# A change to a kernel

A Trainium2 kernel in Tile for eight cores. Each change is traced through the code before it is run; then its result is given, and at the end why.

## The inputs

From the reference program:

~~~python
kernel_name = 'mk_sandwich_d2_jaxref_r8_121982'
~~~

The reference program's inputs, by name, type and shape, before any split over the cores:

~~~text
L0_attn_X: bfloat16 [2, 1024, 128]
L0_attn_W_qkv: bfloat16 [128, 3072]
L0_attn_W_out: bfloat16 [1024, 128]
L0_ffn_norm_weight: bfloat16 [128]
L0_ffn_router_w: bfloat16 [8, 128]
L0_ffn_sw1: bfloat16 [128, 512]
L0_ffn_sb1: bfloat16 [512]
L0_ffn_sw2: bfloat16 [512, 128]
L0_ffn_sb2: bfloat16 [128]
L0_ffn_ew1: bfloat16 [8, 128, 512]
L0_ffn_eb1: bfloat16 [8, 512]
L0_ffn_ew2: bfloat16 [8, 512, 128]
L0_ffn_eb2: bfloat16 [8, 128]
L1_attn_Wq: bfloat16 [2048, 128]
L1_attn_Wk: bfloat16 [2048, 128]
L1_attn_Wv: bfloat16 [2048, 128]
L1_attn_Wo: bfloat16 [128, 2048]
L1_attn_lambda_q1: bfloat16 [8, 128]
L1_attn_lambda_k1: bfloat16 [8, 128]
L1_attn_lambda_q2: bfloat16 [8, 128]
L1_attn_lambda_k2: bfloat16 [8, 128]
L1_attn_rms_scale: bfloat16 [256]
L1_ffn_w1_w: bfloat16 [512, 128]
L1_ffn_w1_s: bfloat16 [512]
L1_ffn_w2_w: bfloat16 [512, 128]
L1_ffn_w2_s: bfloat16 [512]
L1_ffn_h1_w: bfloat16 [512, 512]
L1_ffn_h1_s: bfloat16 [512]
L1_ffn_h2_w: bfloat16 [512, 512]
L1_ffn_h2_s: bfloat16 [512]
L1_ffn_w3_w: bfloat16 [128, 512]
L1_ffn_w3_s: bfloat16 [128]
~~~

## The kernel

This version passes the check below. Parts that the changes do not touch are left out, as marked.

~~~python
import math
import concourse.bass as bass
from concourse import mybir
from concourse.masks import make_identity
AF = mybir.ActivationFunctionType
ALU = mybir.AluOpType
AX = mybir.AxisListType.X
ENG = mybir.EngineType
BF, F16, F32, I32, U32 = (
    mybir.dt.bfloat16,
    mybir.dt.float16,
    mybir.dt.float32,
    mybir.dt.int32,
    mybir.dt.uint32,
# ... lines 15 to 33 left out
def kernel(tc, ins, outs):
    nc = tc.nc
    V, S, G, T = nc.vector, nc.scalar, nc.gpsimd, nc.tensor
    out = outs[0]
    with (
        tc.tile_pool(name="cst", bufs=1) as cst,
        tc.tile_pool(name="ps", bufs=1, space=bass.MemoryType.PSUM) as ps,
    ):
        cur = {}
        def ptile(tag, shape, dt=F32):
            return ps.tile(shape, dt, name="ps" + tag, tag=tag, bufs=2 if tag == "S" else 1)
        def wk(shape, dt, name, **kw):
            return cur["wk"].tile(shape, dt, name=name, **kw)
        def st(shape, dt, name, **kw):
            return cur["st"].tile(shape, dt, name=name, **kw)
# ... lines 49 to 59 left out
        G.memset(rows[:], 0.0)
# ... lines 61 to 82 left out
        for r0, n, src in layout:
            nc.sync.dma_start(out=rows[r0 : r0 + n, :], in_=src)
# ... lines 85 to 110 left out
        G.memset(ones32[:], 1.0)
        bd = cst.tile([128, 128], F32, name="bd")
        G.memset(bd[:], 0.0)
        G.memset(bd[0:64, 0:64], 1.0)
        G.memset(bd[64:128, 64:128], 1.0)
        mhalf = cst.tile([128, 8], F32, name="mhalf")
        G.memset(mhalf[:], -0.5)
        onesb = cst.tile([128, 1], BF, name="onesb")
        G.memset(onesb[:], 1.0)
        iota = cst.tile([128, 8], F32, name="iota")
        for e in range(8):
            G.memset(iota[:, e : e + 1], float(e))
        cbt = [cst.tile([128, 9], F32, name="cbt%d" % r) for r in range(2)]
        for r in range(2):
            G.memset(cbt[r][:, 8:9], 1.0)
        idb = cst.tile([128, 128], BF, name="idb")
        idh = cst.tile([128, 128], F16, name="idh")
        V.tensor_copy(idb[:], id32[:])
        V.tensor_copy(idh[:], id32[:])
        ident = {F32: id32, BF: idb, F16: idh}
# ... lines 131 to 136 left out
        fi = cst.tile([1, 1], I32, name="fi")
        w1T = cst.tile([128, 512], BF, name="w1T")
        w2T = cst.tile([128, 512], BF, name="w2T")
        h1T = cst.tile([128, 4, 512], BF, name="h1T")
# ... lines 141 to 146 stand in the diff
                    if not held.get(t):
                        held[t] = True
                        return t
                yield
        def rel(t):
            held[t] = False
        def rest(n):
            for _ in range(n):
                yield
        def step(side):
            for g in list(side):
                try:
                    next(g)
                except StopIteration:
                    side.remove(g)
        def drain(side):
            while side:
                step(side)
        def run(g):
            res = None
            while True:
                try:
                    next(g)
                except StopIteration as e:
                    return e.value
        anchor = [None]
        def delay(inst):
            if anchor[0] is not None:
                tc.add_manual_dep(inst.ins, anchor[0].ins.name, mybir.DependencyInfo(mybir.DependencyClass.NoSync, mybir.DependencyReason.DATA), reason="exchange latency")
        def exchange(dst, src, pattern, kind):
            with tc.collective(replica_groups=GROUPS, shared_outs=[dst[:]], sems=1) as cc:
                (recv,) = cc.sems
                inc = cc.remote_dma_broadcast_einops(dst[:], src, remote_sem=recv, **{kind: pattern})
                cc.wait_inc(recv, inc, acquire=[dst[:]])
        def network(safe):
# ... lines 182 to 185 left out
            def guard():
                sq = wk([128, 384], BF, "sq", bufs=1)
                acc = wk([128, 2], F32, "sqacc")
                S.activation(sq[:], W[:], AF.Square, accum_out=acc[:, 0:1])
                S.activation(sq[:, 0:128], Wo0[:], AF.Square, accum_out=acc[:, 1:2])
                pg = ptile("E", [128, 2, 128])
# ... lines 192 to 194 left out
                gr = wk([128, 2, 128], BF, "gr", bufs=1)
                V.tensor_tensor(out=gr[:], in0=pg[:], in1=bd[:].unsqueeze(1).to_broadcast([128, 2, 128]), op=ALU.mult)
                pf = ptile("B", [128, 2])
                T.matmul(pf[:], lhsT=ones32[:], rhs=acc[:], start=True, stop=True)
                pm = ptile("O", [128, 2, 128])
# ... lines 200 to 202 left out
                m = wk([128, 128], F32, "gm", bufs=1)
                S.copy(m[:], pm[:, 0, :])
                f2 = wk([128, 2], F32, "f2")
                V.tensor_scalar(out=f2[:], in0=pf[:], scalar1=1e17, scalar2=1.0, op0=ALU.min, op1=ALU.max)
                f1 = wk([128, 1], F32, "f1")
                V.tensor_tensor(out=f1[:], in0=f2[:, 0:1], in1=f2[:, 1:2], op=ALU.mult)
                V.tensor_scalar(out=gF[:], in0=f1[:], scalar1=F16_LIMIT, scalar2=0.0, op0=ALU.is_lt, op1=ALU.add)
                yield
                rs = wk([128, 1], F32, "grs")
                pr = wk([128, 128], F32, "gpr", bufs=1)
                V.scalar_tensor_tensor(out=pr[:], in0=pm[:, 1, :], scalar=1.0, in1=m[:], op0=ALU.mult, op1=ALU.mult, accum_out=rs[:])
                pt = ptile("B", [128, 2])
                T.matmul(pt[:, 0:1], lhsT=bd[:], rhs=rs[:], start=True, stop=True)
                lim = (L0_LIMIT / (SC0 * 128.0)) ** 4
                yield
                V.tensor_scalar(out=gam[:], in0=pt[:, 0:1], scalar1=lim, scalar2=gF[:], op0=ALU.is_lt, op1=ALU.mult)
            if safe:
                Wd = st([128, 384], F32, "W32")
                V.tensor_copy(Wd[:], W[:])
                Wod = st([128, 128], F32, "Wo32")
# ... lines 223 to 225 left out
            mv0 = [st([128, 8, 2], F32, "mv0", tag="mv0%d" % b) for b in range(2)]
            hT, KT, QT, Va = [], [], [], []
            for b in range(2):
                t = "s" if safe else "%d" % b
                hT.append(None)
                KT.append(None)
                QT.append(None)
                Va.append(None)
            def alloc0(b):
                t = "s" if safe else "%d" % b
                hT[b] = st([128, 8, 128], D0, "hT", tag="hT" + t)
                KT[b] = st([128, 8, 128], D0, "KT", tag="KT" + t)
                QT[b] = st([128, 8, 128], D0, "QT", tag="QT" + t)
                Va[b] = st([128, 8, 2, 65], D0, "Va", tag="Va" + t)
                G.memset(Va[b][:, :, :, 64:65], 1.0)
            xc = [st([128, 128], F32, "xc", tag="xc%d" % b) for b in range(2)]
            mu = [st([128, 2], F32, "mu", tag="mu%d" % b) for b in range(2)]
            def scaled(o, i, g, eng):
                if safe:
                    V.tensor_copy(o, i)
                elif eng == "v":
                    V.tensor_scalar(out=o, in0=i, scalar1=g, scalar2=0.0, op0=ALU.mult, op1=ALU.add)
                else:
                    S.activation(o, i, AF.Copy, scale=g)
            def norm0(b, half, fast):
# ... lines 251 to 253 left out
                rs = wk([128, 4], F32, "rs0", bufs=2)
# ... lines 255 to 259 left out
                V.tensor_scalar(out=ve[:], in0=mv0[b][:, sl, 1], scalar1=1e-5, scalar2=0.0, op0=ALU.add, op1=ALU.add)
                G.tensor_tensor(out=rs[:], in0=ve[:], in1=mhalf[:, 0:4], op=ALU.pow)
                return rs
            def apply0(b, half, rs, act):
                h = wk([128, 4, 128], D0, "h0", tag="h0" + sfx, bufs=2)
                nm = wk([128, 4], F32, "nm0", bufs=2)
# ... lines 266 to 268 left out
                for i in range(4):
                    c = 4 * half + i
                    if act and i >= 2:
                        S.activation(h[:, i, :], x[b][:, c, :], AF.Identity, scale=rs[:, i : i + 1], bias=nm[:, i : i + 1])
# ... lines 273 to 275 left out
            def flip0(b, half, h, tag, eng):
                pt = ptile(tag, [128, 4, 128], D0)
                for i in range(4):
                    T.transpose(pt[:, i, :], h[:, i, :], ident[D0][:])
                o = hT[b][:, 4 * half : 4 * half + 4, :]
                if eng == "v":
                    V.tensor_copy(o, pt[:])
                else:
                    S.copy(o, pt[:])
            def proj(b, i, half, dst, g, tag, eng):
                pk = ptile(tag, [128, 4, 128])
                T.matmul(pk[:], lhsT=Wd[:, i:384:3], rhs=hT[b][:, 4 * half : 4 * half + 4, :], start=True, stop=True)
                scaled(dst[:, 4 * half : 4 * half + 4, :], pk[:], g, eng)
# ... lines 289 to 293 left out
            def own(b):
                V.tensor_copy(mu[b][:], mv0[b][:, bass.ds(pid, 1), :].rearrange("p a f -> p (a f)"))
                V.tensor_scalar(out=xc[b][:], in0=x[b][:, bass.ds(pid, 1), :].rearrange("p a f -> p (a f)"), scalar1=mu[b][:, 0:1], scalar2=0.0, op0=ALU.subtract, op1=ALU.add)
            def head(b):
# ... lines 298 to 307 left out
                flip0(b, 0, h0, "A", "v")
                h1 = apply0(b, 1, rs[1], not safe)
                next(gg, None)
                proj(b, 1, 0, KT[b], gF[:], "O", "v")
                proj(b, 0, 0, QT[b], gam[:], "E", "s")
                flip0(b, 1, h1, "B", "v")
                proj(b, 1, 1, KT[b], gF[:], "A", "s")
                vproj(b, 0, "O", "v")
                vproj(b, 1, "E", "v")
            def head_late(b):
                alloc0(b)
                for half in range(2):
                    rs = norm0(b, half, False)
# ... lines 321 to 337 stand in the diff
                own(b)
            def safe_probs(score, scale):
                s = ptile("S", [128, 2, 512])
                for n in range(2):
# ... lines 342 to 345 left out
                V.tensor_scalar(out=nm[:], in0=m[:], scalar1=-scale, scalar2=0.0, op0=ALU.mult, op1=ALU.add)
                e = wk([128, 8, 128], F32, "e")
                S.activation(e[:].rearrange("p a b -> p (a b)"), s[:].rearrange("p a b -> p (a b)"), AF.Exp, scale=scale, bias=nm[:])
                pT = wk([128, 8, 128], F32, "pT")
                for n in range(2):
                    pt = ptile("A", [128, 4, 128])
                    for c in range(4):
                        T.transpose(pt[:, c, :], e[:, 4 * n + c, :], id32[:])
                    V.tensor_copy(pT[:, 4 * n : 4 * n + 4, :], pt[:])
                return pT
            snd, rcv = [None, None], [None, None]
            def send_tile(b):
                snd[b] = st([128, 8, 128], D0, "snd", tag="snds" if safe else "snd%d" % b)
            def normalize(Os):
                On = wk([128, 4, 128], D0, "On", tag="On" + sfx)
                rl = wk([128, 2, 4], F32, "rl0")
                for j in range(2):
                    V.reciprocal(rl[:, j, :], Os[j][:, :, 64])
                for j in range(2):
# ... lines 365 to 371 stand in the diff
                OT = wk([128, 4, 128], D0, "OT", tag="OT" + sfx)
# ... lines 373 to 379 stand in the diff
                if qh == 0:
                    send_tile(b)
                V.tensor_copy(snd[b][:, 4 * qh : 4 * qh + 4, :], po[:])
                rel(t)
                if qh == 1:
                    rcv[b] = st([128, 8, 128], D0, "rcv", tag="rcvs" if safe else "rcv%d" % b)
                    exchange(rcv[b], snd[b][:], "R p S f -> S p R f", "rearrange")
            def l0_safe(b):
                for qh in range(2):
                    Os = [ptile("OE"[j], [128, 4, 65]) for j in range(2)]
# ... lines 390 to 395 left out
                    run(post0(b, qh, normalize(Os)))
            var = [None, None]
            def advance(b, o, eps, dt, name):
                s6 = wk([128, 6], F32, "as6")
                V.bn_stats(s6[:], o)
                junk = wk([128, 128], F32, "junk", bufs=1)
# ... lines 402 to 406 left out
                V.tensor_scalar(out=ve[:], in0=mv[:, 1:2], scalar1=1e-5, scalar2=0.0, op0=ALU.add, op1=ALU.add)
                r = wk([128, 1], F32, "ar")
                G.tensor_tensor(out=r[:], in0=ve[:], in1=mhalf[:, 0:1], op=ALU.pow)
                pv = mu[b][:, 1:2] if var[b] is None else var[b][:]
                vpe = wk([128, 1], F32, "vpe")
                V.tensor_scalar(out=vpe[:], in0=pv, scalar1=eps or 0.0, scalar2=0.0, op0=ALU.add, op1=ALU.add)
                q = wk([128, 1], F32, "aq")
                V.tensor_scalar(out=q[:], in0=mv[:, 1:2], scalar1=r[:], scalar2=cov[:], op0=ALU.mult, op1=ALU.add)
                s = wk([128, 1], F32, "as")
                if eps is not None:
                    v2 = wk([128, 1], F32, "av2")
                    V.tensor_scalar(out=v2[:], in0=q[:], scalar1=r[:], scalar2=vpe[:], op0=ALU.mult, op1=ALU.add)
                    G.tensor_tensor(out=s[:], in0=v2[:], in1=mhalf[:, 0:1], op=ALU.pow)
                t = wk([128, 128], F32, "at")
                V.tensor_scalar(out=t[:], in0=o, scalar1=mv[:, 0:1], scalar2=r[:], op0=ALU.subtract, op1=ALU.mult)
                if eps is None:
                    x4 = wk([128, 128], BF, name)
                    V.scalar_tensor_tensor(out=x4[:], in0=t[:], scalar=mu[b][:, 0:1], in1=xc[b][:], op0=ALU.add, op1=ALU.add)
                    return x4
                xn = wk([128, 128], F32, "xn%d" % b, tag="xn%d" % b, bufs=2)
                V.tensor_tensor(out=xn[:], in0=t[:], in1=xc[b][:], op=ALU.add)
                xc[b] = xn
                vn = wk([128, 1], F32, "vn%d" % b, tag="vn%d" % b, bufs=2)
                V.tensor_scalar(out=vn[:], in0=q[:], scalar1=r[:], scalar2=pv, op0=ALU.mult, op1=ALU.add)
                var[b] = vn
                h = wk([128, 128], dt, name, tag=name + sfx)
                V.tensor_scalar(out=h[:], in0=xn[:], scalar1=s[:], scalar2=0.0, op0=ALU.mult, op1=ALU.add)
                return h
            ag = [None, None]
            src1 = [None, None]
# ... lines 437 to 444 stand in the diff
                    if k == 0:
                        delay(mm)
# ... lines 447 to 453 stand in the diff
                V.tensor_scalar(out=nTb[:], in0=pn[:], scalar1=vec[:, 36:37], scalar2=0.0, op0=ALU.mult, op1=ALU.add)
                nT = wk([128, 128], F32, "nT")
                V.tensor_scalar(out=nT[:], in0=pn[:], scalar1=vec[:, 36:37], scalar2=0.0, op0=ALU.mult, op1=ALU.add)
                rel(t)
                yield
# ... lines 459 to 465 stand in the diff
                    V.tensor_scalar(out=z[:], in0=pl[:], scalar1=-1.0, scalar2=80.0, op0=ALU.mult, op1=ALU.min)
                    rel(t)
                    yield
                    ez = wk([128, 8], F32, "ez")
                    with tc.high_priority():
                        S.activation(ez[:], z[:], AF.Exp)
                    pr = wk([128, 8], F32, "pr")
                    V.tensor_scalar(out=pr[:], in0=ez[:], scalar1=1.0, scalar2=0.0, op0=ALU.add, op1=ALU.add)
# ... lines 474 to 479 left out
                    V.tensor_scalar(out=sm[:], in0=mx[:, 0:1], scalar1=mx[:, 1:2], scalar2=1e-6, op0=ALU.add, op1=ALU.add)
# ... lines 481 to 484 left out
                    ws = wk([128, 2], F32, "ws")
                    V.tensor_scalar(out=ws[:], in0=mx[:, 0:2], scalar1=sm[:], scalar2=0.0, op0=ALU.mult, op1=ALU.add)
                    c2 = wk([128, 8], F32, "c2")
                    V.tensor_scalar(out=c2[:], in0=iota[:], scalar1=ixf[:, 1:2], scalar2=ws[:, 1:2], op0=ALU.is_equal, op1=ALU.mult)
# ... lines 489 to 505 stand in the diff
                        if e in PE_BIAS:
                            T.matmul(ph[:, c, :], lhsT=rows[0:36, :], rhs=idb[0:36, 4 * e + c : 4 * e + c + 1].to_broadcast([36, 128]), start=False, stop=True)
                    hb = wk([128, 4, 128], BF, "hb", tag="hb", bufs=4)
                    if e in PE_BIAS and act():
                        S.activation(hb[:], ph[:], AF.Relu)
                    elif e in PE_BIAS:
                        V.tensor_scalar(out=hb[:], in0=ph[:], scalar1=0.0, scalar2=0.0, op0=ALU.max, op1=ALU.add)
                    else:
                        V.tensor_tensor(out=hb[:], in0=ph[:], in1=nb1[:, 4 * e : 4 * e + 4].unsqueeze(2).to_broadcast([128, 4, 128]), op=ALU.max)
                    hbs[e] = hb
                    rel(t)
                def w2(e):
                    for c in range(4):
                        T.matmul(eo[:, e % 4, :], lhsT=hbs[e][:, c, :], rhs=ew2[:, e, c, :], start=(c == 0), stop=(c == 3 and e < 8))
                    if e == 8:
                        T.matmul(eo[:, 0, :], lhsT=cT[:], rhs=cbias[:], start=False, stop=True)
                def fold(e):
                    na = wk([128, 128], F32, "facc", tag="facc", bufs=3)
                    if e == 0:
                        V.tensor_scalar(out=na[:], in0=eo[:, 0, :], scalar1=cb[:, 0:1], scalar2=0.0, op0=ALU.mult, op1=ALU.add)
                    else:
                        V.scalar_tensor_tensor(out=na[:], in0=eo[:, e % 4, :], scalar=cb[:, e : e + 1], in1=acc[0][:], op0=ALU.mult, op1=ALU.add)
# ... lines 528 to 532 left out
                    if e >= 2:
                        fold(e - 2)
                    yield
                w2(8)
# ... lines 537 to 547 stand in the diff
                rel(t)
                ag[b] = st([128, 8, 258], D1, "ag", tag="ags" if safe else "ag%d" % b)
                exchange(ag[b], src1[b][:], "R p f -> S p R f", "repeat")
            Q1 = [[None] * 4, [None] * 4]
            P = [{}, {}]
# ... lines 553 to 559 stand in the diff
                        T.matmul(pq[:, i, :], lhsT=com["t"][:, m // 2, (m % 2) * 128 : (m % 2) * 128 + 128], rhs=src1[b][:, 130:258], start=True, stop=True)
                    qt = st([128, 4, 128], D1, "q1", tag="q1%d%s" % (mq, "s" if safe else "%d" % b))
                    if mq % 2 or safe:
                        V.tensor_copy(qt[:], pq[:])
                    else:
                        S.copy(qt[:], pq[:])
                    Q1[b][mq] = qt
                    rel(t)
                    yield
            def l1_scores(i):
                b, o, c = i // 16, i // 8 % 2, i % 8
                s = ptile("S", [128, 2, 512])
# ... lines 572 to 574 left out
            def l1_exp(i, s):
                b, o, c = i // 16, i // 8 % 2, i % 8
                pt = cur["pp"].tile([128, 8, 128], BF, name="P", tag="P", bufs=20)
                anchor[0] = S.activation(pt[:].rearrange("p a b -> p (a b)"), s[:].rearrange("p a b -> p (a b)"), AF.Exp, scale=SC1)
                P[b][o, c] = pt
            oacc = [None, None]
            def l1_values(b, o):
# ... lines 582 to 590 stand in the diff
                            pT = safe_probs(lambda s, n: [T.matmul(s[:, n, 128 * k : 128 * k + 128], lhsT=qm, rhs=ag[b][:, 4 * n + k, 130:258], start=True, stop=True) for k in range(4)], SC1)
                        for c in range(8):
                            l = pT[:, c, :] if safe else P[b][o, c][:, 2 * hh + i, :]
                            T.matmul(U[:, i, :], lhsT=l, rhs=ag[b][:, c, 0:129], start=(c == 0), stop=(c == 7))
                        if i == 0:
                            yield
                    rl = wk([128, 2], F32, "rl1")
                    V.reciprocal(rl[:], U[:, :, 128])
                    rl2 = wk([128, 1], F32, "rl2")
                    V.tensor_tensor(out=rl2[:], in0=rl[:, 1:2], in1=com["lam"][:, h : h + 1], op=ALU.mult)
# ... lines 601 to 611 stand in the diff
                UT = wk([128, 4, 128], D1, "UT", tag="UT" + sfx)
# ... lines 613 to 619 stand in the diff
                TU = wk([128, 4, 128], D1, "TU", tag="TU" + sfx)
# ... lines 621 to 627 stand in the diff
                    T.matmul(pm[:, hh : hh + 1], lhsT=TU[:, hh, :], rhs=one, start=True, stop=True)
                ms = wk([128, 4], F32, "ms")
                V.tensor_scalar(out=ms[:], in0=pm[:], scalar1=1.0 / 256.0, scalar2=1e-5, op0=ALU.mult, op1=ALU.add)
# ... lines 631 to 637 stand in the diff
                yield
                yield
                for hh in range(4):
                    na = wk([128, 128], F32, "oacc%d" % b, tag="oacc%d" % b, bufs=2)
                    if oacc[b] is None:
                        V.tensor_scalar(out=na[:], in0=pb[:, hh, :], scalar1=rr[:, hh : hh + 1], scalar2=0.0, op0=ALU.mult, op1=ALU.add)
                    else:
                        V.scalar_tensor_tensor(out=na[:], in0=pb[:, hh, :], scalar=rr[:, hh : hh + 1], in1=oacc[b][:], op0=ALU.mult, op1=ALU.add)
                    oacc[b] = na
                rel(t)
# ... lines 648 to 661 stand in the diff
                yield
                th = wk([128, 4, 128], F32, "th", bufs=1)
                S.activation(th[:], pa[:], AF.Tanh, scale=0.5)
# ... lines 665 to 671 stand in the diff
                yield
                hb = wk([128, 4, 128], BF, "hb1", tag="hb1%d" % b, bufs=1)
                V.scalar_tensor_tensor(out=hb[:], in0=gg[:], scalar=0.5, in1=pc[:], op0=ALU.mult, op1=ALU.mult)
                rel(t)
# ... lines 676 to 691 stand in the diff
                x4 = advance(b, po[:], None, BF, "x4")
                rel(t)
                fin = wk([128, 8, 128], BF, "fin", bufs=1)
                exchange(fin, x4[:], "R p f -> S p R f", "repeat")
                nc.sync.dma_start(out=out[b].rearrange("(r p) f -> p r f", p=128), in_=fin[:])
            def prep_l1():
                cs = st([128, NW], D1, "cs")
                if safe:
                    wq = st([128, 2, 128], F32, "wq32")
                    wk_ = st([128, 2, 128], F32, "wk32")
                    wv = st([128, 2, 128], F32, "wv32")
                    wo = st([128, 256], F32, "wo32")
                    for d, s in ((wq, wq1), (wk_, wk1), (wv, wv1), (wo, wo1)):
# ... lines 705 to 711 stand in the diff
                rsc = wk([128, 2], F32, "rsc")
                V.tensor_scalar(out=rsc[:], in0=vec[:, 62:64], scalar1=1.0 - LAMBDA_INIT, scalar2=0.0, op0=ALU.mult, op1=ALU.add)
                woT = wk([128, 2, 128], D1, "woT", tag="woT" + sfx, bufs=1)
# ... lines 715 to 721 stand in the diff
                for e in range(2):
                    T.matmul(pa[:, 2, :], lhsT=wv[:, e, :], rhs=wv[:, e, :], start=(e == 0), stop=(e == 1))
                for e in range(2):
                    T.matmul(pa[:, 3, :], lhsT=wv[:, e, :], rhs=woT[:, e, :], start=(e == 0), stop=(e == 1))
                V.tensor_copy(cs[:, 256:512], pa[:, 2:4, :].rearrange("p a b -> p (a b)"))
                ll = wk([128, 2], F32, "ll")
                V.tensor_tensor(out=ll[:], in0=vec[:, 64:68:2], in1=vec[:, 65:68:2], op=ALU.mult)
                if safe:
                    V.tensor_copy(cs[:, 0:256], pa[:, 0:2, :].rearrange("p a b -> p (a b)"))
                    G.memset(cs[:, 513:514], 0.0)
                else:
                    a = wk([128, 2, 128], BF, "A", bufs=1)
# ... lines 734 to 740 stand in the diff
                V.tensor_scalar(out=le[:], in0=pl[:], scalar1=38.0, scalar2=0.0, op0=ALU.min, op1=ALU.add)
                rel(t)
                yield
                ex = wk([128, 2], F32, "lex")
                S.activation(ex[:], le[:], AF.Exp)
# ... lines 746 to 752 stand in the diff
                    n1 = wk([128, 2, 128], BF, "N1", bufs=1)
# ... lines 754 to 760 stand in the diff
                    n2 = wk([128, 2, 128], F32, "N2", bufs=1)
                    V.tensor_copy(n2[:], pn2[:])
                    rel(t)
                    rs = wk([128, 2], F32, "grs1")
                    n3 = wk([128, 128], F32, "N3", bufs=1)
                    for m in range(2):
# ... lines 767 to 773 stand in the diff
                    lim = (L1_LIMIT / (128.0 * SC1)) ** 8
                    V.tensor_scalar(out=g1[:], in0=pt[:], scalar1=lim, scalar2=0.0, op0=ALU.is_lt, op1=ALU.add)
                    rel(t)
                    V.tensor_tensor(out=cs[:, 0:256].rearrange("p (a b) -> p a b", a=2), in0=a[:], in1=g1[:].unsqueeze(2).to_broadcast([128, 2, 128]), op=ALU.mult)
# ... lines 778 to 780 left out
                    G.memset(cs[:, 516:520], 0.0)
                com["t"] = st([128, 8, NW], D1, "com")
                exchange(com["t"], cs[:], "R p f -> S p R f", "repeat")
                yield from rest(6)
                lam = st([128, 8], F32, "lam")
                tails = com["t"][:, :, 512:514] if safe else com["t"][:, :, 512:516].bitcast(F32)
                delay(V.tensor_copy(lam[:], tails[:, :, 0]))
                com["lam"] = lam
                if not safe:
                    oks = wk([128, 8], F32, "oks")
                    delay(V.tensor_copy(oks[:], tails[:, :, 1]))
# ... lines 792 to 804 stand in the diff
                V.tensor_copy(vecb[:], pv[:, 0:36])
                V.tensor_scalar(out=nb1[:], in0=vec[:, 0:36], scalar1=-1.0, scalar2=0.0, op0=ALU.mult, op1=ALU.add)
                rel(t)
                yield
            def prep_ffn0():
                z = wk([128, 36, 9], BF, "zb", bufs=1)
                G.memset(z[:], 0.0)
                es = [e for e in range(9) if e not in PE_BIAS]
# ... lines 813 to 819 stand in the diff
                        T.matmul(pb[0:9, :], lhsT=z[:, 4 * e + c, :], rhs=ew2[:, e, c, :], start=(e == es[0] and c == 0), stop=(e == es[-1] and c == 3))
                    yield
                V.tensor_tensor(out=cbias[:], in0=pb[0:9, :], in1=b2[:], op=ALU.add)
                rel(t)
            def prep_ffn1():
                jobs = []
                for n, c0, dst in ((w1n, 45, w1T), (w2n, 49, w2T)):
                    jobs.append(([n[:, c, :] for c in range(4)], [vec[:, c0 + c : c0 + c + 1] for c in range(4)], dst[:]))
                for n, c0, dst in ((h1n, 53, h1T), (h2n, 57, h2T)):
# ... lines 829 to 851 stand in the diff
                    rel(t)
                    yield
            def prep():
# ... lines 855 to 867 stand in the diff
                        run(l1_project(b, o, Un))
                    run(ffn1_b(b, run(ffn1_a(b))))
                return
            side = []
            gap = [False]
            def act():
# ... lines 874 to 882 stand in the diff
                yield from rest(1)
                yield from head_late(1)
            def l0_scores(i):
                b, qh, c = i // 16, i // 8 % 2, i % 8
                s = ptile("S", [128, 2, 512])
# ... lines 888 to 892 left out
            def l0_values(i):
                b, qh, c = i // 16, i // 8 % 2, i % 8
                if c == 0:
                    Os[0] = [ptile("OE"[j], [128, 4, 65]) for j in range(2)]
                for j in range(2):
                    for g in range(4):
                        T.matmul(Os[0][j][:, g, :], lhsT=P[0][i][:, j, g * 128 : (g + 1) * 128], rhs=Va[b][:, c, j, :], start=(c == 0 and g == 0), stop=(c == 7), skip_group_check=True)
                if c == 7:
                    return normalize(Os[0])
            if True:
                head(0)
                side += [tail_q0(), prep()]
                ss = {0: l0_scores(0), 1: l0_scores(1)}
                for i in range(32):
                    pt = cur["pp"].tile([128, 2, 512], BF, name="P", tag="P", bufs=20)
                    anchor[0] = S.activation(pt[:], ss.pop(i)[:], AF.Exp, scale=SC0)
                    P[0][i] = pt
                    if i + 2 < 32:
                        ss[i + 2] = l0_scores(i + 2)
                    if i >= 1:
# ... lines 913 to 925 stand in the diff
                    step(side)
                qs = l1_q(0)
                side.insert(0, qs)
                while Q1[0][3] is None:
                    step(side)
                gap[0] = False
# ... lines 932 to 946 stand in the diff
                        while Q1[1][3] is None:
                            if q1gen is None and ag[1] is not None:
                                q1gen = l1_q(1)
                                side.insert(0, q1gen)
                            step(side)
                        side.append(finish(1))
                    l1_exp(i, ss.pop(i))
                    if i + 2 < 32:
                        ss[i + 2] = l1_scores(i + 2)
                    if q1gen is None and ag[1] is not None:
# ... lines 957 to 968 stand in the diff
                yield from late(b)
        with (
            tc.tile_pool(name="fst", bufs=1) as cur["st"],
            tc.tile_pool(name="fwk", bufs=2) as cur["wk"],
            tc.tile_pool(name="fpp", bufs=1) as cur["pp"],
        ):
            network(False)
        held.clear()
        v = nc.values_load(fi[0:1, 0:1], min_val=0, max_val=1)
        with tc.If(v != 0):
            with (
                tc.tile_pool(name="sst", bufs=1) as cur["st"],
                tc.tile_pool(name="swk", bufs=1) as cur["wk"],
            ):
                network(True)
~~~

## The check

Each version is built for the chip and then run in the instruction-level simulator with its race detector on. The run must end, and the outputs must be finite and agree with the reference within bounds. A version can fail by a data race, a semaphore race, a deadlock, NaN or inf, wrong values, a read of memory that it has not written, or a refusal by the build. The simulator fills memory that was never written with NaN and refuses most reads of bytes that still belong to an earlier tile. Tile gives a tile its slot at its first write; tiles of one tag take their slots in the order in which the code first writes them, while other ready work may be reordered; a deadlock over slots is found when the kernel is built.

## Change 1, to the kernel above

~~~diff
--- before.py
+++ after.py
@@ -141,6 +141,7 @@
         h2T = cst.tile([128, 4, 512], BF, name="h2T")
         w3T = cst.tile([128, 4, 128], BF, name="w3T")
         held = {}
+        side_tags = ["A", "B"]
         def acq(*tags):
             while True:
                 for t in tags:
@@ -321,17 +322,17 @@
                     yield from rest(2)
                     h = apply0(b, half, rs, False)
                     yield
-                    t = yield from acq("A", "B")
+                    t = yield from acq(*side_tags)
                     flip0(b, half, h, t, "v")
                     rel(t)
                     yield
                 for half in range(2):
                     for i, dst, g in ((1, KT[b], gF), (0, QT[b], gam)):
-                        t = yield from acq("A", "B")
+                        t = yield from acq(*side_tags)
                         proj(b, i, half, dst, g[:], t, "v")
                         rel(t)
                         yield
-                    t = yield from acq("A", "B")
+                    t = yield from acq(*side_tags)
                     vproj(b, half, t, "v")
                     rel(t)
                     yield
@@ -365,7 +366,7 @@
                     V.tensor_tensor(out=On[:, :, 64 * j : 64 * j + 64], in0=Os[j][:, :, 0:64], in1=rl[:, j, :].unsqueeze(2).to_broadcast([128, 4, 64]), op=ALU.mult)
                 return On
             def post0(b, qh, On):
-                t = yield from acq("A", "B")
+                t = yield from acq(*side_tags)
                 pt = ptile(t, [128, 4, 128], D0)
                 for g in range(4):
                     T.transpose(pt[:, g, :], On[:, g, :], ident[D0][:])
@@ -373,7 +374,7 @@
                 V.tensor_copy(OT[:], pt[:])
                 rel(t)
                 yield
-                t = yield from acq("A", "B")
+                t = yield from acq(*side_tags)
                 po = ptile(t, [128, 4, 128])
                 for g in range(4):
                     T.matmul(po[:, g, :], lhsT=OT[:, g, :], rhs=Wod[:], start=True, stop=True)
@@ -437,8 +438,8 @@
             for b in range(2):
                 src1[b] = st([128, 258], D1, "src1", tag="src1%d" % b)
                 G.memset(src1[b][:, 128:130], 1.0)
-            def ffn0(b, phtags, eotag, act, lat):
-                t = yield from acq("A", "B")
+            def ffn0(b, act, lat):
+                t = yield from acq(*side_tags)
                 pf = ptile(t, [128, 128])
                 for k in range(8):
                     mm = T.matmul(pf[:], lhsT=ident[D0][:], rhs=rcv[b][:, k, :], start=(k == 0), stop=(k == 7))
@@ -447,7 +448,7 @@
                 n = advance(b, pf[:], 1e-13, F32, "n0")
                 rel(t)
                 yield from rest(lat)
-                t = yield from acq("A", "B")
+                t = yield from acq(*side_tags)
                 pn = ptile(t, [128, 128])
                 T.transpose(pn[:], n[:], id32[:])
                 nTb = wk([128, 128], BF, "nTb")
@@ -459,7 +460,7 @@
                 cb = cbt[b]
                 cT = wk([9, 128], F32, "cT")
                 def router():
-                    t = yield from acq(*phtags)
+                    t = yield from acq(*side_tags)
                     pl = ptile(t, [128, 8])
                     T.matmul(pl[:], lhsT=nT[:], rhs=vec[:, 37:45], start=True, stop=True)
                     z = wk([128, 8], F32, "z")
@@ -489,17 +490,17 @@
                     V.tensor_scalar(out=cb[:, 0:8], in0=iota[:], scalar1=ixf[:, 0:1], scalar2=ws[:, 0:1], op0=ALU.is_equal, op1=ALU.mult)
                     V.tensor_tensor(out=cb[:, 0:8], in0=cb[:, 0:8], in1=c2[:], op=ALU.add)
                     yield
-                    t = yield from acq(*phtags)
+                    t = yield from acq(*side_tags)
                     pc = ptile(t, [128, 128])
                     T.transpose(pc[0:9, :], cb[:], id32[:])
                     V.tensor_copy(cT[:], pc[0:9, :])
                     rel(t)
                 yield from router()
-                t = yield from acq(eotag)
-                eo = ptile(t, [128, 4, 128])
+                te = yield from acq(*reversed(side_tags))
+                eo = ptile(te, [128, 4, 128])
                 hbs, acc = {}, [None]
                 def w1(e):
-                    t = yield from acq(*phtags)
+                    t = yield from acq(*side_tags)
                     ph = ptile(t, [128, 4, 128])
                     for c in range(4):
                         T.matmul(ph[:, c, :], lhsT=ew1[:, e, c * 128 : (c + 1) * 128], rhs=nTb[:], start=True, stop=e not in PE_BIAS)
@@ -537,11 +538,11 @@
                 fold(7)
                 yield
                 fold(8)
-                rel(eotag)
+                rel(te)
                 h = advance(b, acc[0][:], 1e-5, D1, "h2")
                 V.tensor_copy(src1[b][:, 0:128], h[:])
                 yield from rest(lat)
-                t = yield from acq("A", "B")
+                t = yield from acq(*side_tags)
                 pt = ptile(t, [128, 128], D1)
                 T.transpose(pt[:], h[:], ident[D1][:])
                 V.tensor_copy(src1[b][:, 130:258], pt[:])
@@ -553,7 +554,7 @@
             com = {}
             def l1_q(b):
                 for mq in range(4):
-                    t = yield from acq("A", "B")
+                    t = yield from acq(*side_tags)
                     pq = ptile(t, [128, 4, 128])
                     for i in range(4):
                         m = 4 * mq + i
@@ -582,9 +583,8 @@
                 Un = wk([128, 4, 128], D1, "Un", tag="Un" + sfx)
                 for hh in range(4):
                     h = 4 * o + hh
-                    t = "OE"[h % 2]
-                    assert not held.get(t)
-                    U = ptile(t, [128, 2, 129])
+                    tu = yield from acq("O", "E")
+                    U = ptile(tu, [128, 2, 129])
                     for i in range(2):
                         if safe:
                             qm = Q1[b][h // 2][:, (2 * h + i) % 4, :]
@@ -601,11 +601,12 @@
                     u2 = wk([128, 128], F32, "u2")
                     V.tensor_scalar(out=u2[:], in0=U[:, 1, 0:128], scalar1=rl2[:], scalar2=0.0, op0=ALU.mult, op1=ALU.add)
                     V.scalar_tensor_tensor(out=Un[:, hh, :], in0=U[:, 0, 0:128], scalar=rl[:, 0:1], in1=u2[:], op0=ALU.mult, op1=ALU.subtract)
+                    rel(tu)
                     yield
                 return Un
             def l1_project(b, o, Un):
                 cm = com["t"]
-                t = yield from acq("A", "B")
+                t = yield from acq(*side_tags)
                 pt = ptile(t, [128, 4, 128], D1)
                 for hh in range(4):
                     T.transpose(pt[:, hh, :], Un[:, hh, :], ident[D1][:])
@@ -613,7 +614,7 @@
                 V.tensor_copy(UT[:], pt[:])
                 rel(t)
                 yield
-                t = yield from acq("A", "B")
+                t = yield from acq(*side_tags)
                 pg = ptile(t, [128, 4, 128])
                 for hh in range(4):
                     T.matmul(pg[:, hh, :], lhsT=cm[:, 4 * o + hh, 256:384], rhs=UT[:, hh, :], start=True, stop=True)
@@ -621,7 +622,7 @@
                 V.tensor_tensor(out=TU[:], in0=pg[:], in1=UT[:], op=ALU.mult)
                 rel(t)
                 yield
-                t = yield from acq("A", "B")
+                t = yield from acq(*side_tags)
                 pm = ptile(t, [128, 4])
                 one = ones32[:, 0:1] if safe else onesb[:]
                 for hh in range(4):
@@ -631,7 +632,7 @@
                 rel(t)
                 rr = wk([128, 4], F32, "rr")
                 G.tensor_tensor(out=rr[:], in0=ms[:], in1=mhalf[:, 0:4], op=ALU.pow)
-                t = yield from acq("A", "B")
+                t = yield from acq(*side_tags)
                 pb = ptile(t, [128, 4, 128])
                 for hh in range(4):
                     T.matmul(pb[:, hh, :], lhsT=UT[:, hh, :], rhs=cm[:, 4 * o + hh, 384:512], start=True, stop=True)
@@ -648,14 +649,14 @@
             def ffn1_a(b):
                 h3 = advance(b, oacc[b][:], 1e-5, BF, "h3")
                 yield from rest(4)
-                t = yield from acq("A", "B")
+                t = yield from acq(*side_tags)
                 pt = ptile(t, [128, 128], BF)
                 T.transpose(pt[:], h3[:], idb[:])
                 h3T = wk([128, 128], BF, "h3T")
                 V.tensor_copy(h3T[:], pt[:])
                 rel(t)
                 yield
-                ta = yield from acq("A", "B")
+                ta = yield from acq(*side_tags)
                 pa = ptile(ta, [128, 4, 128])
                 for c in range(4):
                     T.matmul(pa[:, c, :], lhsT=w1T[:, c * 128 : (c + 1) * 128], rhs=h3T[:], start=True, stop=True)
@@ -665,7 +666,7 @@
                 gg = wk([128, 4, 128], F32, "gg", bufs=1)
                 V.scalar_tensor_tensor(out=gg[:], in0=th[:], scalar=1.0, in1=pa[:], op0=ALU.add, op1=ALU.mult)
                 rel(ta)
-                t = yield from acq("A", "B")
+                t = yield from acq(*side_tags)
                 pc = ptile(t, [128, 4, 128])
                 for c in range(4):
                     T.matmul(pc[:, c, :], lhsT=w2T[:, c * 128 : (c + 1) * 128], rhs=h3T[:], start=True, stop=True)
@@ -676,16 +677,16 @@
                 return hb
             def ffn1_b(b, hb):
                 for wT in (h1T, h2T):
-                    t = yield from acq("A", "B")
+                    t = yield from acq(*side_tags)
                     pa = ptile(t, [128, 4, 128])
                     for oc in range(4):
                         for ic in range(4):
                             T.matmul(pa[:, oc, :], lhsT=wT[:, ic, oc * 128 : (oc + 1) * 128], rhs=hb[:, ic, :], start=(ic == 0), stop=(ic == 3))
                     hb = wk([128, 4, 128], BF, "hb2")
-                    S.activation(hb[:], pa[:], AF.Gelu)
-                    rel(t)
-                    yield
-                t = yield from acq("A", "B")
+                    delay(S.activation(hb[:], pa[:], AF.Gelu))
+                    rel(t)
+                    yield
+                t = yield from acq(*side_tags)
                 po = ptile(t, [128, 128])
                 for ic in range(4):
                     T.matmul(po[:], lhsT=hb[:, ic, :], rhs=w3T[:, ic, :], start=(ic == 0), stop=(ic == 3))
@@ -705,7 +706,7 @@
                         V.tensor_copy(d[:], s[:])
                 else:
                     wq, wk_, wv, wo = wq1, wk1, wv1, wo1
-                t = yield from acq("A", "B")
+                t = yield from acq(*side_tags)
                 pw = ptile(t, [128, 2, 128], D1)
                 for e in range(2):
                     T.transpose(pw[:, e, :], wo[:, e * 128 : (e + 1) * 128], ident[D1][:])
@@ -715,7 +716,7 @@
                 V.tensor_tensor(out=woT[:], in0=pw[:], in1=rsc[:].unsqueeze(2).to_broadcast([128, 2, 128]), op=ALU.mult)
                 rel(t)
                 yield
-                t = yield from acq("A", "B")
+                t = yield from acq(*side_tags)
                 pa = ptile(t, [128, 4, 128])
                 for m in range(2):
                     T.matmul(pa[:, m, :], lhsT=wq[:, m, :], rhs=wk_[:, m, :], start=True, stop=True)
@@ -734,7 +735,7 @@
                     V.tensor_scalar(out=a[:], in0=pa[:, 0:2, :], scalar1=500.0, scalar2=-500.0, op0=ALU.min, op1=ALU.max)
                 rel(t)
                 yield
-                t = yield from acq("A", "B")
+                t = yield from acq(*side_tags)
                 pl = ptile(t, [128, 2])
                 T.matmul(pl[:], lhsT=ones32[:], rhs=ll[:], start=True, stop=True)
                 le = wk([128, 2], F32, "le")
@@ -746,7 +747,7 @@
                 tail = cs[:, 512:514] if safe else cs[:, 512:516].bitcast(F32)
                 V.tensor_scalar(out=tail[:, 0:1], in0=ex[:, 0:1], scalar1=ex[:, 1:2], scalar2=LAMBDA_INIT, op0=ALU.subtract, op1=ALU.add)
                 if not safe:
-                    t = yield from acq("A", "B")
+                    t = yield from acq(*side_tags)
                     pn = ptile(t, [128, 2, 128])
                     for m in range(2):
                         T.matmul(pn[:, m, :], lhsT=a[:, m, :], rhs=a[:, m, :], start=True, stop=True)
@@ -754,7 +755,7 @@
                     V.tensor_copy(n1[:], pn[:])
                     rel(t)
                     yield
-                    t = yield from acq("A", "B")
+                    t = yield from acq(*side_tags)
                     pn2 = ptile(t, [128, 2, 128])
                     for m in range(2):
                         T.matmul(pn2[:, m, :], lhsT=n1[:, m, :], rhs=n1[:, m, :], start=True, stop=True)
@@ -767,7 +768,7 @@
                         V.scalar_tensor_tensor(out=n3[:], in0=n2[:, m, :], scalar=1.0, in1=n2[:, m, :], op0=ALU.mult, op1=ALU.mult, accum_out=rs[:, m : m + 1])
                     yield
                     yield
-                    t = yield from acq("A", "B")
+                    t = yield from acq(*side_tags)
                     pt = ptile(t, [128, 2])
                     T.matmul(pt[:], lhsT=ones32[:], rhs=rs[:], start=True, stop=True)
                     g1 = wk([128, 2], F32, "g1")
@@ -792,13 +793,13 @@
                     om = wk([128, 1], F32, "om")
                     V.tensor_reduce(out=om[:], in_=oks[:], axis=AX, op=ALU.min)
                     yield
-                    t = yield from acq("A", "B")
+                    t = yield from acq(*side_tags)
                     pt = ptile(t, [128, 2])
                     T.matmul(pt[0:1, 0:1], lhsT=om[:], rhs=ones32[:, 0:1], start=True, stop=True)
                     V.tensor_scalar(out=fi[:], in0=pt[0:1, 0:1], scalar1=127.5, scalar2=0.0, op0=ALU.is_lt, op1=ALU.add)
                     rel(t)
             def prep_vec():
-                t = yield from acq("A", "B")
+                t = yield from acq(*side_tags)
                 pv = ptile(t, [128, 128], BF)
                 T.transpose(pv[:], rows[:], idb[:])
                 V.tensor_copy(vec[:], pv[:, 0:68])
@@ -813,7 +814,7 @@
                 for e in es:
                     G.tensor_copy(z[:, 4 * e : 4 * e + 4, e], vecb[:, 4 * e : 4 * e + 4])
                 yield
-                t = yield from acq("A", "B")
+                t = yield from acq(*side_tags)
                 pb = ptile(t, [128, 128])
                 for e in es:
                     for c in range(4):
@@ -829,23 +830,14 @@
                     for oc in range(4):
                         jobs.append(([n[:, oc, 128 * c : 128 * c + 128] for c in range(4)], [vec[:, c0 + oc : c0 + oc + 1]], dst[:, :, oc * 128 : (oc + 1) * 128]))
                 jobs.append(([w3n[:, 128 * c : 128 * c + 128] for c in range(4)], [vec[:, 61:62]], w3T[:]))
-                scs = []
                 for blocks, scale, dst in jobs:
-                    sc = st([128, 4, 128], BF, "wsc", tag="wsc%d" % len(scs))
-                    if len(scale) == 1:
-                        src = blocks[0]
-                        for c in range(4):
-                            G.tensor_scalar(out=sc[:, c, :], in0=blocks[c], scalar1=scale[0], scalar2=0.0, op0=ALU.mult, op1=ALU.add)
-                    else:
-                        for c in range(4):
-                            G.tensor_scalar(out=sc[:, c, :], in0=blocks[c], scalar1=scale[c], scalar2=0.0, op0=ALU.mult, op1=ALU.add)
-                    scs.append(sc)
-                yield
-                for k, (_, _, dst) in enumerate(jobs):
-                    t = yield from acq("A", "B")
+                    sc = wk([128, 4, 128], BF, "wsc", bufs=3)
+                    for c in range(4):
+                        V.tensor_scalar(out=sc[:, c, :], in0=blocks[c], scalar1=scale[c % len(scale)], scalar2=0.0, op0=ALU.mult, op1=ALU.add)
+                    t = yield from acq(*side_tags)
                     pt = ptile(t, [128, 4, 128], BF)
                     for c in range(4):
-                        T.transpose(pt[:, c, :], scs[k][:, c, :], idb[:])
+                        T.transpose(pt[:, c, :], sc[:, c, :], idb[:])
                     if len(dst.shape) == 2:
                         dst = dst.rearrange("p (a b) -> p a b", a=4)
                     V.tensor_copy(dst, pt[:])
@@ -855,13 +847,14 @@
                 yield from prep_vec()
                 yield from prep_l1()
             if safe:
+                side_tags[:] = ["A", "B", "E", "O"]
                 anchor[0] = None
                 for b in range(2):
                     run(head_late(b)) if b else (head(b), proj(b, 0, 1, QT[b], gam[:], "A", "v"), own(b))
                     l0_safe(b)
                     if b == 0:
                         run(prep_l1())
-                    run(ffn0(b, ("A", "E"), "B", lambda: False, 0))
+                    run(ffn0(b, lambda: False, 0))
                     run(l1_q(b))
                     for o in range(2):
                         Un = run(l1_values(b, o))
@@ -874,9 +867,9 @@
                 return gap[0]
             def late(b):
                 yield from rest(4)
-                yield from ffn0(b, ("A", "E") if gap[0] else ("A",), "B", act, 4)
+                yield from ffn0(b, act, 4)
             def tail_q0():
-                t = yield from acq("A", "B")
+                t = yield from acq(*side_tags)
                 proj(0, 0, 1, QT[0], gam[:], t, "v")
                 rel(t)
                 own(0)
@@ -913,13 +906,12 @@
                         On = l0_values(i - 1)
                         if On is not None:
                             side.append(chain0(i - 1, On) if False else post_then((i - 1) // 16, (i - 1) // 8 % 2, On, post0, late))
-                    if i == 8:
-                        side.append(prep_ffn0())
                     step(side)
                 On = l0_values(31)
                 gap[0] = True
                 side.insert(0, post_then(1, 1, On, post0, late))
-                held["O"] = held["E"] = False
+                side_tags[:] = ["A", "O", "E", "B"]
+                side.append(prep_ffn0())
                 side.append(prep_ffn1())
                 P[0].clear()
                 while ag[0] is None:
@@ -932,15 +924,23 @@
                 vals, done = [], []
                 ss = {0: l1_scores(0), 1: l1_scores(1)}
                 q1gen = None
+                exps_done = [False]
+                left = [2, 2]
+                def project(b, o, Un):
+                    yield from l1_project(b, o, Un)
+                    left[b] -= 1
                 def finish(b):
-                    Us = []
                     for o in range(2):
                         while (o, 7) not in P[b]:
                             yield
                         Un = yield from l1_values(b, o)
-                        side.append(l1_project(b, o, Un))
-                    while len(P[b]) < 16 or any(True for _ in ()):
+                        side.insert(0, project(b, o, Un))
+                    while left[b]:
                         yield
+                    hb = yield from ffn1_a(b)
+                    while not exps_done[0]:
+                        yield
+                    yield from ffn1_b(b, hb)
                 side.append(finish(0))
                 for i in range(32):
                     if i == 14:
@@ -957,12 +957,8 @@
                         q1gen = l1_q(1)
                         side.insert(0, q1gen)
                     step(side)
-                gap[0] = True
+                exps_done[0] = True
                 drain(side)
-                f0 = run(ffn1_a(0))
-                run(ffn1_b(0, f0))
-                f1 = run(ffn1_a(1))
-                run(ffn1_b(1, f1))
         def post_then(b, qh, On, post0, late):
             yield from post0(b, qh, On)
             if qh == 1:
~~~

### Trace

1. Hunks in order.
- `side_tags = ["A", "B"]` is a new mutable list, and almost every `acq("A", "B")` becomes `acq(*side_tags)` (PSUM tags A, B, E, O).
- `ffn0` loses `phtags` and `eotag`; `eo` takes `te` from `reversed(side_tags)`.
- `l1_values` acquires and releases O/E instead of asserting that they are free.
- The Gelu in `ffn1_b` gets `delay`.
- `prep_ffn1` scales on VectorE into tag `wsc`, `bufs=3` of `wk`, instead of numbered `st` tiles.
- The safe path sets four side tags.
- `prep_ffn0()` moves from `i == 8` to after the 32-iteration loop.
- `finish` now runs `ffn1_a` and `ffn1_b` itself, with `project`, `left` and `exps_done`.

2. PSUM space. Tag S holds two slots of [128, 2, 512] F32, 4096 bytes per partition each, so four banks. A, B, E and O take one bank each. The total of eight is unchanged, and the Trainium skill's PSUM page gives 8 banks of 2 KiB. Each `ptile` keeps its shape.

3. Can two generators hold one tag? `acq` sets `held[t] = True` and returns with no yield between. The unheld O/E users in the fast network are `head` and `l0_values`; the last is `On = l0_values(31)`, which ends in `normalize`, and only afterwards does `side_tags[:] = ["A", "O", "E", "B"]` run. A generator already waiting on the old pair still finds A or B later. This closes.

4. Can the Python loop spin for ever over tags? `ffn0` holds `te` and needs one more; `l1_values` holds only `tu`; `l1_project` holds only `pb` over its yields; `prep_ffn0` holds only `pb`. In `ffn1_a`, `rel(ta)` precedes the next `acq`. Before the list grows, `te` is B and the others drop A within a step. With four tags, every holder other than `ffn0` finishes without a second tag. No cycle.

5. Safe path: `te` takes O (reversed list), `w1` takes A, and B and E stay free. `safe_probs` uses A unheld while `tu` is O or E, and nothing else runs. `l0_safe` reads `Os` in `normalize` before `post0` acquires anything. Sound.

6. `prep_ffn1` operands: VectorE reads `blocks[c]` with a [128, 1] scalar from `vec`, and `scale[c % len(scale)]` gives index 0 for one scale and c for four. Each `sc` is read by transposes in the same job, so three slots rotate. One [128, 4, 128] BF slot is 1024 bytes, and three replace the numbered set, so space shrinks.

7. P slots (20). `l1_exp(28)` reuses the slot of L1 tile 8, read by `l1_values(0, 1)`. Those reads start once tile 15 exists, near i = 16, and take about eight steps, hence about i = 24. The Gelu waits on exp 31, traced before `exps_done[0] = True`; exp 31 needs tile 11, whose readers are in that same earlier group. No loop back to the Gelu.

8. `finish`: `project` decrements `left[b]` after each projection, so `left` goes 2, 1, 0 before `ffn1_a` reads `oacc[b]`. `step` iterates a copy of `side`, so an insertion is safe. `hb1%d` is per b, so the result kept until `exps_done` does not hold the slot of the other b.

9. The moved `prep_ffn0`. It writes `V.tensor_tensor(out=cbias[:], ...)`; the reader is `T.matmul(eo[:, 0, :], lhsT=cT[:], rhs=cbias[:], ...)` in `w2(8)`. Does the write still come first in code order? Count rounds, one `step(side)` per i.
- i = 16: `post_then(0, 1)` is appended and does its first `post0` part. i = 17: `po` and the exchange, then the first yield of `rest(4)`, through i = 20.
- i = 21: `pf`, then `rest(4)` through i = 24. i = 25: `pn`. i = 26: router `pl`. i = 27, by the printed yields: the weights and `cb`, then a yield.
- i = 28, by the printed yields: `pc`, `te` = B, and expert 0. By the same count, one yield per expert gives e = 3 at 31, e = 4 at round 32 and e = 8 at round 36.
- Round 37 by the same count: `w2(8)` reads `cbias`.

10. The writer. `prep_ffn0` joins `side` after i = 31. Round 32: zeroing `z`, the copies, yield. Round 33: `acq`, then the first expert of `es`, with one yield per expert. With n = len(es), the `cbias` write is traced in round 33 + n, and within a round this generator comes after `late(0)` in the list. The write precedes the read only if n is at most 3, or 4 if one extra yield stands in the omitted router lines 481 to 484. Lines 528 to 532 have room for little but the loop header and its `w1`/`w2` calls.

11. `es = [e for e in range(9) if e not in PE_BIAS]`. The definition of `PE_BIAS` is left out. A safe n needs five or six of nine experts in `PE_BIAS`; a smaller set puts the read first. In the old order the generator was appended at i = 8 and even n = 9 ended near i = 18, well ahead of round 37. No printed line makes `ffn0` wait for `prep_ffn0`: `while ag[0] is None` waits for the reader, not for the writer.

12. Can Tile repair the order? Dependencies come from accesses already traced, so a matmul traced ahead of the only printed writer gets no edge from it. `cbias` would then be read before its first write. Whether an omitted line initialises `cbias` cannot be seen.

13. Weighing. Tags, slots, the Gelu delay and the `finish` rewrite close. The one open access is `rhs=cbias[:]` in round 37, by the printed yields, against a write in round 33 + n, and its margin is negative for most sizes of `es`. The forecast is a read of `cbias` before it is written, with doubt because `PE_BIAS` is unseen.

Verdict before the run: it reads memory that it has not written, or goes out of bounds (chance of passing: 40 in 100).

### Result

The version read memory that it had not written, or went out of bounds.

~~~text
concourse.bass_interp.WorkerFailure: Worker process crashed during simulation: 1 (exit code 1), 3 (exit code 1), 4 (exit code 1), 5 (exit code 1), 6 (exit code 1), 7 (exit code 1), 8 (exit code 1)
Worker 1 raised RuntimeError: Attempt to read data for sbuf tensor cbias_191 (id: 38) accessed memory that's uninitialized
(The other workers' errors are in this exception's `raised`, and on stderr.)
~~~

## Trying a fix

Steps 9 to 12 found this fault. The message names `cbias_191` as uninitialized, in worker 1; the listed workers are 1 and 3 to 8. The patch must trace the `cbias` write before `w2(8)`. A flag at that read does so for any `PE_BIAS` and leaves `prep_ffn0` where the change put it.

~~~diff
--- before.py
+++ after.py
@@ -143,4 +143,5 @@
         held = {}
         side_tags = ["A", "B"]
+        cbias_ready = [False]
         def acq(*tags):
             while True:
@@ -535,4 +536,6 @@
                         fold(e - 2)
                     yield
+                while not cbias_ready[0]:
+                    yield
                 w2(8)
                 fold(7)
@@ -822,4 +825,5 @@
                     yield
                 V.tensor_tensor(out=cbias[:], in0=pb[0:9, :], in1=b2[:], op=ALU.add)
+                cbias_ready[0] = True
                 rel(t)
             def prep_ffn1():
~~~

The read is now traced after the write, so Tile orders it. While waiting, `ffn0` holds only `te`; `prep_ffn0` needs one tag of four and never waits for `ffn0`, so no loop closes. The flag lives outside `network` and is already true on the safe path. The wait keeps one `hb` slot occupied for a few rounds, before the second `ffn0` reaches its experts. The remaining risk is a fault hidden in the rewritten `finish`. Chance of passing: 82 in 100.

The patched version passed the check.

The run confirms that the read of `cbias` now follows its write; the patched version was not run on a chip. The patch cures the fault for any number of rounds and keeps every hunk of change 1. It gives up that `ffn0` may go on to `fold(7)` and its exchange while `prep_ffn0` is unfinished. The old append at `i == 8` was another place. That the wait holds "one `hb` slot" rests on the left-out lines 528 to 532.

## Why change 1 failed

The deciding rule is the language's: Tile records dependencies as instructions are traced, so a read traced before its write gets no edge to it. Before the change the append at `i == 8` protected these lines by round counts alone; no wait joined writer and reader.

The same order would stand on hardware (not run): the bias product would be formed before `cbias` is computed, so it could not be relied on to hold the intended values.

The trace in hindsight. The forecast was right. Steps 9 to 12 decided it, and a recount of the printed yields agrees with their rounds.

Steps 10 to 12 rested on left-out lines: the members of `PE_BIAS`, the router lines (474 to 479 are left out as well as the 481 to 484 that step 10 names), the head of the expert loop in lines 528 to 532, on which step 9's count of one yield per expert rests too, and any other initialisation of `cbias`. The first result settles two points: no earlier write of `cbias` covered all the bytes read, and the read did come first, so `es` was too long for the margin. The exact size of `PE_BIAS` remains unprinted. The patched version passed with the other hunks of change 1 in place, so no second fault showed.

To carry over. When a change moves the start of a generator that fills a shared constant tile, count the yields of writer and reader from their new starting points, or make the reader wait on a flag that the writer sets. In Tile a read traced before its writer gets no dependency on it.
